# A change to a kernel

A Trainium2 kernel in Tile. Each change is traced through the code before it is run; then its result is given, and at the end why.

## The inputs

From the reference program:

~~~python
kernel_name = 'mk_decoder_preln_d1_seqx_r4_23ee3c'
~~~

The reference program's inputs, by name, type and shape:

~~~text
x: float32 [4, 512, 512]
ctx_512: float32 [4, 512, 128]
L0_attn_weight_qkv: float32 [3072, 512]
L0_attn_weight_proj: float32 [512, 2048]
L0_ffn_gate_w: float32 [8, 512]
L0_ffn_w1: float32 [8, 352, 512]
L0_ffn_w2: float32 [8, 352, 512]
L0_ffn_w3: float32 [8, 512, 352]
L0_ffn_sw1: float32 [704, 512]
L0_ffn_sw2: float32 [704, 512]
L0_ffn_sw3: float32 [512, 704]
~~~

## The kernel

This version passes the check below. Parts that the changes do not touch are left out, as marked.

~~~python
from contextlib import ExitStack
import concourse.bass as bass
import concourse.tile as tile
from concourse import mybir
from concourse.masks import make_causal_mask, make_identity
from concourse._compat import with_exitstack
F32 = mybir.dt.float32
BF16 = mybir.dt.bfloat16
AF = mybir.ActivationFunctionType
ALU = mybir.AluOpType
AX = mybir.AxisListType
PSUM = bass.MemoryType.PSUM
P = 128
B, S, HID = 4, 512, 512
NT = S // P
NC = HID // P
NKV, QPG, D = 4, 4, 128
XKV, XG, XD = 8, 4, 16
E, I = 8, 352
IS = 2 * I
# ... lines 21 to 26 stand in the diff
MASK = -3.0e38
@with_exitstack
def decoder_kernel(
    ctx: ExitStack,
# ... lines 31 to 43 left out
):
    nc = tc.nc
    const = ctx.enter_context(tc.tile_pool(name="const", bufs=1))
    xpool = ctx.enter_context(tc.tile_pool(name="xpool", bufs=1))
    small = ctx.enter_context(tc.tile_pool(name="small", bufs=4))
    ident = const.tile([P, P], F32, tag="ident", name="ident")
# ... lines 50 to 55 left out
    nc.gpsimd.affine_select(
# ... lines 57 to 59 left out
        fill=0.0,
        base=0,
        pattern=[[1, P]],
# ... lines 63 to 65 left out
    nc.gpsimd.iota(
        column,
        pattern=[[1, P]],
# ... lines 69 to 72 left out
    back = const.tile([P, TT], F32, tag="back", name="back")
    nc.gpsimd.iota(
        back,
        pattern=[[1, TT]],
        base=-TT,
# ... lines 78 to 80 left out
    rownum = const.tile([P, 1], F32, tag="rownum", name="rownum")
    nc.gpsimd.iota(
        rownum,
        pattern=[[0, 1]],
        base=0,
# ... lines 86 to 103 stand in the diff
    )
    mhalf = const.tile([P, NT], F32, tag="mhalf", name="mhalf")
    nc.gpsimd.memset(mhalf, -0.5)
    before = const.tile([P, E, E], F32, tag="before", name="before")
    nc.gpsimd.memset(before, 1.0)
    nc.gpsimd.affine_select(
        out=before,
        in_=before,
        compare_op=ALU.is_gt,
        fill=0.0,
        base=0,
        pattern=[[1, E], [-1, E]],
        channel_multiplier=0,
    )
    pinned_mm, pinned = True, False
# ... lines 119 to 131 left out
    xb = [xpool.tile([P, NT, HID], F32, tag=f"x{b}", name=f"x{b}") for b in range(B)]
    def norm_parts(b, dst, vector, gpsimd, engine):
        mv = small.tile([P, NT, 2], F32, tag="mv", name=f"mv{b}")
        def moments(s):
            st = small.tile([P, 6], F32, tag="st", name=f"st{b}_{s}")
            vector.bn_stats(st, xb[b][:, s, :])
            vector.bn_aggr(mv[:, s, :], st)
        rstd = small.tile([P, NT], F32, tag="rstd", name=f"rstd{b}")
# ... lines 140 to 158 stand in the diff
    late_pj = ctx.enter_context(ExitStack())
    pj = late_pj.enter_context(tc.tile_pool(name="proj", bufs=1, side="right"))
    late_wp = ctx.enter_context(ExitStack())
    wp = late_wp.enter_context(tc.tile_pool(name="wattn", bufs=1))
# ... lines 163 to 169 left out
    def five(tag, name, parts=(1,) * 5):
        t = wp.tile([P, 5 * S], F32, tag=tag, name=name)
        ends = [S * sum(parts[:k]) for k in range(len(parts) + 1)]
# ... lines 173 to 191 left out
    def prepare(n):
        b, kv = divmod(n, XKV)
        q, k = heads(cqTs[n % NB]), heads(ckTs[n % NB])
        r = (kv % 2) * 64
        if n >= NB:
            sync.dma_start(q[:, XD, :], rows0)
        for h in range(XG):
            sync.dma_start(
                q[h, 0:XD, :], cxnT[r + h * XD : r + (h + 1) * XD, kv // 2, :]
            )
            sync.dma_start(k[h, 0:XD, :], ctxT[kv * XD : (kv + 1) * XD, :])
    with ExitStack() as ph:
        p2 = ph.enter_context(tc.tile_pool(name="a2", bufs=2))
        ps = ph.enter_context(tc.tile_pool(name="aps", bufs=2, space=PSUM))
# ... lines 206 to 210 left out
        for g in range(NKV):
# ... lines 212 to 216 left out
            wqk.append(t)
            if g == 0:
                for c in range(NC):
                    nc.sync.dma_start(wv[:, c], wqkv_v[:, c, :, (QPG + 1) * D :])
            t = pj.tile([P, QPG, HID], F32, tag=f"wpr{g}", name=f"wpr{g}")
            nc.sync.dma_start(
                t,
                wprojT[g * QPG * D : (g + 1) * QPG * D].rearrange(
                    "(h p) d -> p h d", p=P
                ),
            )
            wpr.append(t)
            if g + 1 < B:
# ... lines 230 to 243 stand in the diff
            xns[0], parts = [], []
            def moments(s):
                st = small.tile([P, 6], F32, tag="st", name=f"fst{s}")
                mv = small.tile([P, 2], F32, tag="fmv", name=f"fmv{s}")
                rstd = small.tile([P, 1], F32, tag="frstd", name=f"frstd{s}")
                vector.bn_stats(st, xb[0][:, s, :])
                vector.bn_aggr(mv, st)
                vector.tensor_scalar(rstd, mv[:, 1:2], EPS, None, ALU.add)
                nc.gpsimd.tensor_tensor(rstd, rstd, mhalf[:, 0:1], ALU.pow)
# ... lines 253 to 259 stand in the diff
                xns[0].append(xn)
# ... lines 261 to 272 stand in the diff
        def product(name, operands, done):
            held = []
            def job(k, lhsT, rhs):
                if k == 0:
                    held.append(ps.tile([P, S], F32, tag="mm", name=name))
                tensor.matmul(
                    held[0], lhsT=lhsT, rhs=rhs, start=k == 0, stop=k == len(operands) - 1
                )
                if k == len(operands) - 1:
                    done(held[0])
            return [
                lambda k=k, o=o: job(k, *(o() if callable(o) else o))
# ... lines 285 to 296 stand in the diff
                        (
                            xnTs[b][:, c, s * P : (s + 1) * P],
                            wv[:, c].rearrange("p g d -> p (g d)"),
                        )
                        for c in range(NC)
                    ],
# ... lines 303 to 308 stand in the diff
                    kT = p2.tile([P, S], F32, tag="kT", name=f"kT{b}_{g}")
                    nc.scalar.copy(kT, t)
                    kTs[b, g] = kT
                else:
                    qT = p2.tile([P, S], F32, tag="qT", name=f"qT{b}_{g}_{h}", bufs=3)
                    nc.scalar.mul(qT, t, QSCALE)
                    qTs[b, g, h] = qT
            return product(
                f"pq{b}_{g}_{h}",
                [(wqk[g][:, c, h * D : (h + 1) * D], xnTs[b][:, c, :]) for c in range(NC)],
                done,
            )
        def output(b, g):
            jobs = []
            for s in range(NT if b < B - 1 else 1):
                xs = xb[b][:, s, :]
                jobs += product(
                    f"pj{b}_{g}_{s}",
                    [
                        (outs[b, g][h][:, s * P : (s + 1) * P], wpr[g][:, h, :])
                        for h in range(QPG)
                    ],
                    lambda t, xs=xs: nc.vector.tensor_tensor(xs, t, xs, ALU.add),
                )
            return jobs
# ... lines 334 to 340 stand in the diff
                n = (i + 1) * P
                sc = ps.tile([P, S], F32, tag="sc", name=f"sc{b}_{g}_{h}_{i}")
                tensor.matmul(
                    sc[:, :n], lhsT=qT[:, i * P : n], rhs=kT[:, :n], start=True, stop=True
                )
                nc.vector.tensor_tensor(
                    sc[:, i * P : n], sc[:, i * P : n], maskf, ALU.add
                )
                nc.vector.tensor_reduce(
# ... lines 350 to 356 stand in the diff
                    accum_out=sm[:, i : i + 1],
                )
# ... lines 359 to 410 stand in the diff
                turn_tokens(s, xns[B][s], t)
        def claim_queries():
            nonlocal cqTs
# ... lines 414 to 418 left out
        def claim_values():
            nonlocal rows0, rows1
            *some, t = five("wqk2", "cv", (2, 2, 1))
            vpad.extend(v.rearrange("p (s k d) -> p s k d", s=NT, k=XKV) for v in some)
# ... lines 423 to 438 left out
        early = {
# ... lines 440 to 447 left out
            (3, 1): [lambda: clear_values(0), ones],
            (3, 2): [lambda: clear_values(1)],
            (3, 3): [lambda: pad_values(0)],
# ... lines 451 to 526 stand in the diff
    gate = fpool.tile([P, NC, E], F32, tag="gate", name="gate")
    HALF = P // 2
    late_sh = ctx.enter_context(ExitStack())
    def open_shared():
        nonlocal sh, sw12, swl, sw3, hT
        sh = late_sh.enter_context(tc.tile_pool(name="shared", bufs=1, side="right"))
        sw12 = sh.tile([P, NC, 2, IS - HALF], F32, tag="sw12", name="sw12")
        swl = sh.tile([P, NC, 2, HALF], F32, tag="swl", name="swl")
        sw3 = sh.tile([P, NI, HID], F32, tag="sw3", name="sw3")
        hT = [sh.tile([P, S], F32, tag=f"hT{j}", name=f"shT{j}") for j in range(NI)]
        w12 = [w.rearrange("(c p) i -> p c i", p=P) for w in (sw1T, sw2T)]
        moves = []
        for j in range(NI - 1):
            cols = slice(j * P, (j + 1) * P)
# ... lines 541 to 548 left out
    def group(jobs, bank, name, operands, done):
        held = []
        for k, (lhsT, rhs) in enumerate(operands):
            def job(k=k, lhsT=lhsT, rhs=rhs):
                if k == 0:
                    held.append(bank(name))
                tensor.matmul(
                    held[0], lhsT=lhsT, rhs=rhs, start=k == 0, stop=k == len(operands) - 1
                )
                if k == len(operands) - 1:
                    done(held[0])
# ... lines 560 to 567 left out
    def shared_jobs(b, bank):
        jobs = []
        fn = fnTs[b]
        for j in range(NI - 1):
            sl = []
            def gate_(t, j=j, sl=sl):
                sl.append(sh.tile([P, S], F32, tag="sl", name=f"sl{b}_{j}", bufs=2))
# ... lines 575 to 589 left out
        def both(t):
            sl = sh.tile([P, S], F32, tag="sl", name=f"sl{b}_l", bufs=2)
# ... lines 592 to 617 left out
        return jobs
    with ExitStack() as ph:
        p1 = ph.enter_context(tc.tile_pool(name="c1", bufs=1))
        p2 = ph.enter_context(tc.tile_pool(name="c2", bufs=2))
        ps = ph.enter_context(tc.tile_pool(name="cps", bufs=1, space=PSUM))
        NU = B * XKV
        xn, *more = five("wqk3", "cxn", (4, 1))
        xn = xn.rearrange("p (s d) -> p s d", s=NT)
        for b in range(2, B):
            more.append(p1.tile([P, S], F32, tag=f"ctx{b}", name=f"ctx{b}"))
        for b in range(1, B):
            load_context(b, more[b - 1])
        sync.dma_start(gate, gateT.rearrange("(c p) e -> p c e", p=P))
        def single(name):
# ... lines 632 to 637 stand in the diff
                lambda s=s: turn_tokens(s, xn[:, s, :], single(f"tx{b}_{s}"))
                for s in range(NT)
            ]
        nmxs = {}
        def row_maxima(n, step, mm, tag="s1"):
            q, k = cqTs[n % NB], ckTs[n % NB]
            s, gp = divmod(step, 2)
            if step == 0:
                nmxs[n] = p2.tile([P, NT, XG], F32, tag="nmx", name=f"cnmx{n}")
            scs = [
                ps.tile([P, S], F32, tag=tag, name=f"s1_{n}_{step}_{i}", bufs=3)
# ... lines 649 to 680 left out
        def weights(n, step, mm, tag="s2"):
            q, k = cqTs[n % NB], ckTs[n % NB]
            t, gp = step // 2, 1 - step % 2
            scs = [
                ps.tile([P, S], F32, tag=tag, name=f"s2_{n}_{step}_{i}", bufs=3)
# ... lines 686 to 716 left out
        def take(n, po):
# ... lines 718 to 720 left out
        def add_heads(n, oT):
            b, kv = divmod(n, XKV)
            t = single(f"to{n}")
            for s in range(NT):
                tensor.transpose(quarter(t, s), oT[:, s * P : (s + 1) * P], ident)
            t = t.rearrange("p (s g d) -> p s g d", s=NT, d=32)
            rs = p2.tile([P, NT, XG], F32, tag="rs", name=f"crs{n}")
            vector.reciprocal(rs, t[:, :, :, XD])
            o = p2.tile([P, NT, XG, XD], F32, tag="o", name=f"co{n}")
            vector.tensor_tensor(
                o,
                t[:, :, :, 0:XD],
                rs.unsqueeze(3).to_broadcast([P, NT, XG, XD]),
                ALU.mult,
            )
            xs = xb[b][:, :, kv * 64 : (kv + 1) * 64]
            gpsimd.tensor_tensor(xs, xs, o.rearrange("p s g d -> p s (g d)"), ALU.add)
        def route(b):
# ... lines 739 to 744 stand in the diff
                t = single(f"tf{b}_{s}")
                for c in range(NC):
                    tensor.transpose(quarter(t, c), xn[:, s, c * P : (c + 1) * P], ident)
                scalar.copy(
                    fnTs[b][:, :, s * P : (s + 1) * P],
                    t.rearrange("p (c d) -> p c d", c=NC),
                )
                if s == NT - 1:
                    sync.dma_start(
                        normed[b * S : (b + 1) * S].rearrange("(s p) d -> p s d", p=P), xn
                    )
            return parts, [lambda s=s: tokens(s) for s in range(NT)]
        def logits(b, bank, then):
            held = []
            def part(s):
                if s == 0:
                    t = bank(f"lg{b}")[:, 0 : NT * E]
                    held.append(t.rearrange("p (s e) -> p s e", e=E))
                for c in range(NC):
                    tensor.matmul(
                        held[0][:, s, :],
                        lhsT=fnTs[b][:, c, s * P : (s + 1) * P],
                        rhs=gate[:, c, :],
                        start=c == 0,
                        stop=c == NC - 1,
                    )
                if s == NT - 1:
                    then(held[0])
            return [lambda s=s: part(s) for s in range(NT)]
# ... lines 774 to 782 stand in the diff
            def exp():
                vector.tensor_reduce(mx, lg, AX.X, ALU.max)
                vector.tensor_tensor(
                    pb, lg, mx.unsqueeze(2).to_broadcast([P, NT, E]), ALU.subtract
                )
                scalar.activation(pb, pb, AF.Exp)
            def divide():
                vector.tensor_reduce(mx, pb, AX.X, ALU.add)
                vector.reciprocal(mx, mx)
                vector.tensor_tensor(
                    pb, pb, mx.unsqueeze(2).to_broadcast([P, NT, E]), ALU.mult
                )
                vector.tensor_copy(probs[:, these, :], pb)
# ... lines 796 to 798 left out
            def count():
# ... lines 800 to 809 left out
        def bank(name):
            tag = "fill" if busy else spare[0]
            spare.append(spare.pop(0))
            return ps.tile([P, S], F32, tag=tag, name=name, bufs=3 if tag == "s2" else 1)
        jobs, fill, po, last, oT = [], [], None, None, None
# ... lines 815 to 832 left out
        moments, turn = [], []
        pinned = True
# ... lines 835 to 839 left out
        for i in range(0, LAG, 2):
            n, step = divmod(i, 8)
            mm = []
# ... lines 843 to 850 left out
        for i in range(LAG, NU * 8):
            n, step = divmod(i, 8)
            m, mstep = divmod(i - LAG, 8)
            whole = step % 2 == 0
# ... lines 855 to 884 left out
                nextpo = ps.tile([P, S], F32, tag="po", name=f"cpo{m}")
# ... lines 886 to 890 left out
            if oT is not None and mstep == 4:
                add_heads(*oT)
                if oT[0] % XKV == XKV - 1:
                    b = oT[0] // XKV
                    parts, tokens = route(b)
# ... lines 896 to 909 left out
        for i in range(NU * 8 - LAG, NU * 8, 2):
            m, mstep = divmod(i, 8)
            mm = []
# ... lines 913 to 920 left out
            if mstep == 0:
                po = ps.tile([P, S], F32, tag="po", name=f"cpo{m}")
            last = (m, po, ws[1] + ws[0], mstep // 2)
# ... lines 924 to 933 left out
        parts, tokens = route(B - 1)
# ... lines 935 to 939 left out
        parts = logits(B - 1, single, lambda lg: chosen.extend(choose(B - 1, lg)))
# ... lines 941 to 949 left out
        pinned = pinned_mm = False
    late_wp.close()
    wall = ctx.enter_context(tc.tile_pool(name="wall", bufs=1))
    w1all = wall.tile([P, E, NC, I], F32, tag="w1all", name="w1all")
    w2all = wall.tile([P, E, NC, I], F32, tag="w2all", name="w2all")
    slots, gains = [], []
    with ExitStack() as ph:
        ps = ph.enter_context(tc.tile_pool(name="dps", bufs=1, space=PSUM))
        pd = ph.enter_context(ExitStack())
        p2 = pd.enter_context(tc.tile_pool(name="d2", bufs=1))
# ... lines 960 to 963 left out
        for d in range(1, TT):
            nc.tensor.matmul(
                pos[:, d:, :],
                lhsT=ones16,
                rhs=sel[:, : TT - d, :],
                start=False,
                stop=d == TT - 1,
            )
        tot = ps.tile([P, E], F32, tag="tot", name="tot")
        for d in range(TT):
            nc.tensor.matmul(
                tot, lhsT=ones16, rhs=sel[:, d, :], start=d == 0, stop=d == TT - 1
# ... lines 976 to 982 stand in the diff
        ahead = p2.tile([P, E, E], F32, tag="ahead", name="ahead")
        nc.vector.tensor_tensor(
            ahead, before, ntile.unsqueeze(1).to_broadcast([P, E, E]), ALU.mult
        )
        first = p2.tile([P, E], F32, tag="first", name="first")
        nc.vector.tensor_reduce(first, ahead, AX.X, ALU.add)
        end = p2.tile([P, E], F32, tag="end", name="end")
# ... lines 990 to 999 stand in the diff
        slot = p2.tile([P, TT, E], F32, tag="slot", name="slot")
        nc.vector.tensor_tensor(
            slot, pos, first.unsqueeze(1).to_broadcast([P, TT, E]), ALU.add
        )
        for k in range(2):
            mine = p2.tile([P, TT, E], F32, tag="mine", name=f"mine{k}")
            nc.vector.scalar_tensor_tensor(
                mine, ranks, float(k), slot, ALU.is_equal, ALU.mult
            )
            at = p2.tile([P, TT], F32, tag="at", name=f"at{k}")
            nc.vector.tensor_reduce(at, mine, AX.X, ALU.add)
            t = fpool.tile([P, TT], I32, tag=f"slots{k}", name=f"slots{k}")
            nc.vector.tensor_copy(t, at)
# ... lines 1013 to 1016 left out
            t = fpool.tile([P, TT], F32, tag=f"gains{k}", name=f"gains{k}")
            nc.vector.tensor_reduce(t, mine, AX.X, ALU.add)
            gains.append(t)
        TT2 = 2 * TT
        both = p2.tile([P, TT2], I32, tag="both", name="both")
        for k in range(2):
            nc.vector.tensor_copy(both[:, k * TT : (k + 1) * TT], slots[k])
        parts = []
        for op, value in ((ALU.bitwise_and, P - 1), (ALU.arith_shift_right, 7)):
            i = p2.tile([P, TT2], I32, tag=f"i{value}", name=f"i{value}")
            nc.vector.tensor_scalar(i, both, value, None, op)
            f = p2.tile([P, TT2], F32, tag=f"f{value}", name=f"f{value}")
            nc.vector.tensor_copy(f, i)
# ... lines 1030 to 1036 stand in the diff
            in_tile = p2.tile([P, TT, NTILE], BF16, tag="in_tile", name=f"in_tile{k}")
# ... lines 1038 to 1044 stand in the diff
            nc.vector.tensor_tensor(
                at_place,
                column.unsqueeze(1).to_broadcast([P, TT, P]),
                place[:, half].unsqueeze(2).to_broadcast([P, TT, P]),
                ALU.is_equal,
            )
            nc.vector.tensor_scalar(nums[:, :, 0], in_tile, rownum, None, ALU.mult)
            nc.vector.tensor_tensor(
                nums[:, :, 1],
                in_tile,
                back.unsqueeze(2).to_broadcast([P, TT, NTILE]),
                ALU.mult,
# ... lines 1057 to 1093 left out
        def gather_rows(t):
            xg = rx.tile([P, HID], F32, tag="xg", name=f"xg{t}", bufs=4)
            nc.gpsimd.indirect_dma_start(
                out=xg,
                out_offset=None,
                in_=normed,
                in_offset=bass.IndirectOffsetOnAxis(ap=picked[:, t : t + 1], axis=0),
            )
            xgs[t] = xg
        def turn_rows(t, ps, bufs=2):
            xT = rx.tile([P, NC, P], F32, tag="xT", name=f"xT{t}")
            bank = ps.tile([P, NC, P], F32, tag="t", name=f"xt{t}", bufs=bufs)
            for c in range(NC):
                tensor.transpose(bank[:, c, :], xgs[t][:, c * P : (c + 1) * P], ident)
            nc.scalar.copy(xT, bank)
            xTs[t] = xT
        jobs = shared_jobs(
            B - 1, lambda name: ps.tile([P, S], F32, tag="fill", name=name, bufs=4)
        )
        for job in jobs[:-12]:
# ... lines 1114 to 1119 left out
        for job in jobs[-12:]:
            job()
    late_sh.close()
    rows = out.rearrange("b s d -> (b s) d")
    with ExitStack() as ph:
        wl = ph.enter_context(tc.tile_pool(name="wall3", bufs=1, side="right"))
        p2 = ph.enter_context(tc.tile_pool(name="r2", bufs=2))
        ps = ph.enter_context(tc.tile_pool(name="rps", bufs=2, space=PSUM))
# ... lines 1128 to 1133 left out
        def owner_of(t):
            loads, (e,) = nc.values_load_multi_w_load_instructions(
                owner[0:1, t : t + 1],
                engines=[mybir.EngineType.PE],
                min_val=0,
                max_val=E - 1,
                skip_runtime_bounds_check_because="a count of at most E - 1 by its minimum",
                bass_reorder=False,
            )
            for i in loads:
                tc.keep_in_program_order(i)
            return e
        def project(t, e, w, tag):
            h = ps.tile([P, I], F32, tag=tag, name=f"{tag}_{t}")
            for c in range(NC):
                tensor.matmul(
                    h,
                    lhsT=xTs[t][:, c, :],
                    rhs=w[:, e, c, :],
                    start=c == 0,
                    stop=c == NC - 1,
                )
            return h
        def turn_hidden(t, hm):
            ht = ps.tile([P, len(IC), P], F32, tag="ht", name=f"ht{t}", bufs=1)
            for ic, (i0, m) in enumerate(IC):
                tensor.transpose(ht[:m, ic, :], hm[:, i0 : i0 + m], ident)
            hT = p2.tile([P, len(IC), P], F32, tag="hT", name=f"hT{t}")
            nc.vector.tensor_copy(hT[:, 0:2, :], ht[:, 0:2, :])
            nc.vector.tensor_copy(hT[: I - 256, 2, :], ht[: I - 256, 2, :])
            return hT
        def leave(t, e, hT):
            y = ps.tile([P, HID], F32, tag="y", name=f"y{t}", bufs=1)
            for ic, (_, m) in enumerate(IC):
                tensor.matmul(
                    y,
                    lhsT=hT[:m, ic, :],
                    rhs=w3all[:m, e, ic, :],
                    start=ic == 0,
                    stop=ic == len(IC) - 1,
                )
            yo = p2.tile([P, HID], F32, tag="yo", name=f"yo{t}")
            nc.scalar.activation(yo, y, AF.Copy, scale=gain[:, t : t + 1])
            nc.gpsimd.indirect_dma_start(
                out=rows,
                out_offset=bass.IndirectOffsetOnAxis(ap=picked[:, t : t + 1], axis=0),
                in_=yo,
                in_offset=None,
                bounds_check=B * S - 1,
                oob_is_err=False,
                compute_op=ALU.add,
            )
# ... lines 1186 to 1193 stand in the diff
            sl = p2.tile([P, I], F32, tag="sl", name=f"sl{t}")
            nc.scalar.activation(sl, h1, AF.Silu)
# ... lines 1196 to 1202 stand in the diff
            nc.vector.tensor_tensor(hm, h2, sl, ALU.mult)
            late.append((t, e, hm))
            turned += [(u, o, turn_hidden(u, hm)) for u, o, hm in now[1:]]
            for some in turned:
                leave(*some)
# ... lines 1208 to 1213 stand in the diff
    L0_attn_weight_qkv,
    L0_attn_weight_proj,
    L0_ffn_gate_w,
    L0_ffn_w1,
# ... lines 1218 to 1222 left out
):
# ... lines 1224 to 1241 left out
    for name, a in laid.items():
        a = np.ascontiguousarray(a)
        arrays[f"in_{name}"] = a
        args.append(
            nc.dram_tensor(
# ... lines 1247 to 1249 left out
    args.append(nc.dram_tensor("out_0", (B, S, HID), F32, kind="ExternalOutput").ap())
# ... lines 1251 to 1254 left out
~~~

## The check

Each version is built for the chip and then run in the instruction-level simulator with its race detector on. The run must end, and the outputs must be finite and agree with the reference within bounds. A version can fail by a data race, a semaphore race, a deadlock, NaN or inf, wrong values, a read of memory that it has not written, or a refusal by the build. The simulator fills memory that was never written with NaN and refuses most reads of bytes that still belong to an earlier tile. Tile gives a tile its slot at its first write; tiles of one tag take their slots in the order in which the code first writes them, while other ready work may be reordered; a deadlock over slots is found when the kernel is built.

## Change 1, to the kernel above

~~~diff
--- before.py
+++ after.py
@@ -21,6 +21,7 @@
 NI = -(-IS // P)
 TT = B * NT
 NTILE = (2 * B * S + E * (P - 1)) // P
+COMMON = NTILE - 2
 I32 = mybir.dt.int32
 IC = [(0, 128), (128, 128), (256, 96)]
 EPS = 1e-5
@@ -86,18 +87,18 @@
         channel_multiplier=1,
         allow_small_or_imprecise_dtypes=True,
     )
-    mults = const.tile([P, E, TT], F32, tag="mults", name="mults")
+    mults = const.tile([P, TT], F32, tag="mults", name="mults")
     nc.gpsimd.iota(
         mults,
-        pattern=[[0, E], [P, TT]],
+        pattern=[[P, TT]],
         base=0,
         channel_multiplier=0,
         allow_small_or_imprecise_dtypes=True,
     )
-    tileno = const.tile([P, NTILE, E], F32, tag="tileno", name="tileno")
+    tileno = const.tile([P, NTILE], F32, tag="tileno", name="tileno")
     nc.gpsimd.iota(
         tileno,
-        pattern=[[1, NTILE], [0, E]],
+        pattern=[[1, NTILE]],
         base=0,
         channel_multiplier=0,
         allow_small_or_imprecise_dtypes=True,
@@ -140,19 +141,23 @@
         def scale():
             vector.tensor_scalar(rstd, mv[:, :, 1], EPS, None, ALU.add)
             gpsimd.tensor_tensor(rstd, rstd, mhalf, ALU.pow)
-        def apply():
-            for s in range(NT):
-                engine.tensor_scalar(
-                    dst(s),
-                    xb[b][:, s, :],
-                    mv[:, s, 0:1],
-                    rstd[:, s : s + 1],
-                    ALU.subtract,
-                    ALU.mult,
-                )
-        return [lambda s=s: moments(s) for s in range(NT)] + [scale, apply]
+        def apply(s):
+            engine.tensor_scalar(
+                dst(s),
+                xb[b][:, s, :],
+                mv[:, s, 0:1],
+                rstd[:, s : s + 1],
+                ALU.subtract,
+                ALU.mult,
+            )
+        return (
+            [lambda s=s: moments(s) for s in range(NT)]
+            + [scale]
+            + [lambda s=s: apply(s) for s in range(NT)]
+        )
     QSCALE = float(1.0 / D**0.5)
-    OFF = [0, 128, 384, 768]
+    Q = 32
+    CELL = [0, 4, 7, 9]
     fpool = ctx.enter_context(tc.tile_pool(name="ffn", bufs=1))
     dram = ctx.enter_context(tc.tile_pool(name="dram", bufs=1, space=bass.MemoryType.DRAM))
     normed = dram.tile([B * S + 1, HID], F32, tag="normed", name="normed")
@@ -230,14 +235,11 @@
                 nc.sync.dma_start(
                     xb[g + 1], x[g + 1].rearrange("(s p) d -> p s d", p=P)
                 )
-        xns, xnTs, vs, kTs, qTs, outs = {}, {}, {}, {}, {}, {}
+        xns, xnTs, vs, v4s, kTs, qTs, turned, outs = {}, {}, {}, {}, {}, {}, {}, {}
         def norm(b, name):
+            xns[b] = []
             def inputs(s):
-                if s == 0:
-                    xns[b] = [
-                        p2.tile([P, HID], F32, tag="xn", name=f"{name}_{s}", bufs=4)
-                        for s in range(NT)
-                    ]
+                xns[b].append(p2.tile([P, HID], F32, tag="xn", name=f"{name}_{s}"))
                 return xns[b][s]
             return norm_parts(b % B, inputs, vector, nc.gpsimd, vector)
         def norm_first():
@@ -253,7 +255,7 @@
                 parts.append((mv, rstd))
             def apply(s):
                 mv, rstd = parts[s]
-                xn = p2.tile([P, HID], F32, tag="xn", name=f"xn0_{s}", bufs=4)
+                xn = p2.tile([P, HID], F32, tag="xn", name=f"xn0_{s}")
                 vector.tensor_scalar(
                     xn, xb[0][:, s, :], mv[:, 0:1], rstd, ALU.subtract, ALU.mult
                 )
@@ -261,12 +263,13 @@
             moments(0)
             for s in range(1, NT):
                 moments(s)
-                apply(s - 1)
-            apply(NT - 1)
+                if s < NT - 1:
+                    apply(s - 1)
+            return apply
         def turn(b, s):
             if s == 0:
                 xnTs[b] = p2.tile([P, NC, S], F32, tag="xnT", name=f"xnT{b}", bufs=1)
-            t = ps.tile([P, NC, P], F32, tag="t", name=f"xt{b}_{s}")
+            t = ps.tile([P, NC, P], F32, tag="mm", name=f"xt{b}_{s}")
             for c in range(NC):
                 tensor.transpose(t[:, c, :], xns[b][s][:, c * P : (c + 1) * P], ident)
             nc.scalar.copy(xnTs[b][:, :, s * P : (s + 1) * P], t)
@@ -285,12 +288,17 @@
                 for k, o in enumerate(operands)
             ]
         def values(b):
-            jobs, vs[b] = [], {}
+            jobs = []
+            vs[b] = dram.tile([NKV, Q, S // Q, D], F32, tag=f"vs{b}", name=f"vs{b}")
             for s in range(NT):
                 def done(t, s=s):
-                    v = p2.tile([P, NKV, D], F32, tag="v", name=f"v{b}_{s}", bufs=5)
-                    nc.scalar.copy(v.rearrange("p g d -> p (g d)"), t)
-                    vs[b][s] = v
+                    v = p2.tile([P, HID], F32, tag="xn", name=f"v{b}_{s}")
+                    nc.scalar.copy(v, t)
+                    for k in range(P // Q):
+                        nc.sync.dma_start(
+                            vs[b][:, :, s * (P // Q) + k, :].rearrange("g r d -> r g d"),
+                            v[k * Q : (k + 1) * Q].rearrange("r (g d) -> r g d", g=NKV),
+                        )
                 jobs += product(
                     f"pv{b}_{s}",
                     [
@@ -303,6 +311,11 @@
                     done,
                 )
             return jobs
+        def spread(b, g):
+            v4 = p2.tile([P, S // Q, D], F32, tag="v4", name=f"v4_{b}_{g}", bufs=1)
+            for a in range(P // Q):
+                nc.sync.dma_start(v4[a * Q : (a + 1) * Q], vs[b][g])
+            v4s[b, g] = v4
         def project(b, g, h):
             def done(t):
                 if h == QPG:
@@ -334,7 +347,16 @@
         def scores(u):
             b, g, h = u
             qT, kT = qTs.pop(u), kTs[b, g]
-            pr = p2.tile([P, 10 * P], F32, tag="pr", name=f"pr{b}_{g}_{h}")
+            pr = [
+                p2.tile(
+                    [P, (i + 1) * P],
+                    F32,
+                    tag=f"pr{i}",
+                    name=f"pr{b}_{g}_{h}_{i}",
+                    bufs=PRB[i],
+                )
+                for i in range(NT)
+            ]
             nmx = small.tile([P, NT], F32, tag="nmx", name=f"nmx{b}_{g}_{h}")
             sm = small.tile([P, NT], F32, tag="sm", name=f"sm{b}_{g}_{h}")
             def part(i):
@@ -350,7 +372,7 @@
                     nmx[:, i : i + 1], sc[:, :n], AX.X, ALU.max, negate=True
                 )
                 nc.scalar.activation(
-                    pr[:, OFF[i] : OFF[i] + n],
+                    pr[i],
                     sc[:, :n],
                     AF.Exp,
                     bias=nmx[:, i : i + 1],
@@ -359,52 +381,66 @@
             def divide():
                 rs = small.tile([P, NT], F32, tag="rs", name=f"rs{b}_{g}_{h}")
                 vector.reciprocal(rs, sm)
-                for j in range(NT):
-                    w = pr[:, OFF[j] : OFF[j] + (j + 1) * P]
-                    nc.vector.tensor_scalar(w, w, rs[:, j : j + 1], None, ALU.mult)
-            return pr, [lambda i=i: part(i) for i in range(NT)], divide
-        def attend(u, pr):
-            b, g, h = u
-            prT = p2.tile([P, NT, S], F32, tag="prT", name=f"prT{b}_{g}_{h}", bufs=1)
-            def part(i):
-                t = ps.tile([P, NC, P], F32, tag="t", name=f"tp{b}_{g}_{h}_{i}")
-                for j in range(i + 1):
-                    tensor.transpose(
-                        t[:, j, :], pr[:, OFF[i] + j * P : OFF[i] + (j + 1) * P], ident
+                for i in range(NT):
+                    vector.tensor_scalar(pr[i], pr[i], rs[:, i : i + 1], None, ALU.mult)
+            def turn_blocks():
+                if h == 0:
+                    turned[b, g] = p2.tile(
+                        [P, QPG, 10, P], F32, tag="prT", name=f"prT{b}_{g}", bufs=1
                     )
-                copy = nc.scalar.copy if i == 1 else nc.vector.tensor_copy
-                copy(prT[:, : i + 1, i * P : (i + 1) * P], t[:, : i + 1, :])
-            def last():
-                po = ps.tile([P, S], F32, tag="po", name=f"po{b}_{g}_{h}")
-                for j in range(NT):
+                to = turned[b, g][:, h]
+                for i in range(NT):
+                    for j in range(0, i + 1, 2):
+                        c = CELL[j] + i - j
+                        n = min(2, i + 1 - j)
+                        step = 3 if j == 0 else 1
+                        vector.transpose(
+                            to[:, c : c + step * (n - 1) + 1 : step, :],
+                            pr[i][:, j * P : (j + n) * P],
+                        )
+            return [lambda i=i: part(i) for i in range(NT)], divide, turn_blocks
+        def attend(b, g):
+            w, v4 = turned.pop((b, g)), v4s.pop((b, g))
+            po = ps.tile([P, P // Q, QPG, NT, Q], F32, tag="po", name=f"po{b}_{g}", bufs=1)
+            for n in range(S // Q):
+                j, k = divmod(n, P // Q)
+                for a in range(P // Q):
+                    rows = slice(a * Q, (a + 1) * Q)
                     tensor.matmul(
-                        po[:, j * P :],
-                        lhsT=vs[b][j][:, g, :],
-                        rhs=prT[:, j, j * P :],
-                        start=j == 0,
-                        stop=j == NT - 1,
+                        po[:, a, :, j:, :],
+                        lhsT=v4[rows, n, :],
+                        rhs=w[rows, :, CELL[j] : CELL[j] + NT - j, k * Q : (k + 1) * Q],
+                        start=n == 0,
+                        stop=n == S // Q - 1,
                     )
+            for h in range(QPG):
                 o = pj.tile([P, S], F32, tag="oT", name=f"oT{b}_{g}_{h}", bufs=NKV * QPG)
-                nc.scalar.copy(o, po)
+                nc.scalar.copy(
+                    o.rearrange("p (i a r) -> p a i r", i=NT, r=Q), po[:, :, h]
+                )
                 outs.setdefault((b, g), []).append(o)
-            return [lambda i=i: part(i) for i in range(NT)] + [last]
         units = [(b, g, h) for b in range(B) for g in range(NKV) for h in range(QPG)]
         pinned = True
-        norm_first()
+        apply = norm_first()
         pinned = False
-        idle = ps.tile([P, S], F32, tag="po", name="idle")
+        idle = ps.tile([P, P // Q, QPG, NT, Q], F32, tag="po", name="idle", bufs=1)
+        idle = idle[:, 0].rearrange("p h i r -> p (h i r)")
         def keep_busy(count):
             for _ in range(count):
                 tensor.transpose(idle[:, 0:P], ident, ident)
         for s, count in enumerate((20, 8, 9, 4)):
             keep_busy(count)
             turn(0, s)
+            if s + 2 < NT:
+                pinned = True
+                apply(s + 2)
+                pinned = False
         keep_busy(5)
         for job in project(0, 0, QPG) + project(0, 0, 0):
             job()
-        waiting, ahead, held, norms = values(0), [], None, []
+        waiting, ahead, norms = values(0), [], []
         def enter_tile(s):
-            t = ps.tile([P, S], F32, tag="t", name=f"tx0_{s}")
+            t = ps.tile([P, S], F32, tag="mm", name=f"tx0_{s}")
             if s < 0:
                 turn_context(0, t)
             else:
@@ -451,76 +487,75 @@
         }
         for _ in range(2):
             waiting.pop(0)()
-        for n, u in enumerate(units + [None]):
-            between, turns = [lambda: None] * NT, []
-            take = 4 if u is not None else len(waiting)
-            vals = []
-            if u is not None:
-                b, g, h = u
-                pr, between, divide = scores(u)
-                if (b, g) == (0, 0):
-                    take = (6, 8, 0, 0)[h]
-                elif h == QPG - 1 and g < NKV - 1 and n > 12:
-                    take = 0
-                if b > 0 and (g, h) == (0, 0):
-                    vals = values(b)
-                    waiting[:0] = vals[:NC]
-                    del vals[:NC]
-                if b == B - 1 and g * QPG + h > 10:
-                    turns = [(lambda s: lambda: enter_tile(s))(g * QPG + h - 12)]
-                if (g, h) == (1, 0):
-                    norms = norm(b + 1, f"xn{b + 1}")
-                if h + 1 < QPG:
-                    ahead = project(b, g, h + 1)
-                elif g + 1 < NKV:
-                    ahead = project(b, g + 1, QPG) + project(b, g + 1, 0)
-                elif b + 1 < B:
-                    turns = [lambda s=s: turn(b + 1, s) for s in range(NT)]
-            room = [1, 1, 1, 1, 1, 1, 0, 2] if held else [1, 1, 1, 1, 0, 0, 0, 0]
-            total = min(take, len(waiting)) + len(ahead) + (8 if turns and b + 1 < B else 0)
-            for k in (1, 2, 0, 3, 7, 5, 4) * 2:
-                room[k] += sum(room) < total
-            for k in (5, 4, 0, 3, 2, 1) * 2:
-                room[k] -= sum(room) > total and room[k] > 0
-            steps = attend(*held) if held else []
-            for k in range(2 * NT):
-                if k < NT:
-                    between[k]()
-                    if turns:
-                        turns.pop(0)()
-                        if not turns and b + 1 < B:
-                            ahead = project(b + 1, 0, QPG) + project(b + 1, 0, 0)
-                elif steps:
-                    steps.pop(0)()
-                for _ in range(room[k]):
-                    late = k == NT - 1 and g == NKV - 1 and h == QPG - 1 and ahead
-                    some = waiting if late and waiting else ahead or waiting
-                    if some:
-                        some.pop(0)()
-            for job in ahead:
-                job()
-            ahead = []
-            for step in steps:
-                step()
-            if u is not None:
-                pinned = True
-                divide()
-                if norms:
-                    norms.pop(0)()
-                pinned = False
-                if b == B - 1:
-                    for job in early.get((g, h), []):
-                        job()
-            else:
-                prepare(0)
-            if held:
-                b_, g_, h_ = held[0]
-                if h_ == QPG - 1 and (b_, g_) != (B - 1, NKV - 1):
-                    waiting += output(b_, g_)
-            for job in vals:
-                job()
-            held = (u, pr) if u is not None else None
-        assert not waiting
+        PRB = [2, 2, 1, 1]
+        LAST = (2, 3, 3, 2)
+        def quota(b, g, h):
+            if b == 0:
+                return ((5, 5, 4, 0) if g == 0 else (3, 5, 5, 3))[h]
+            if b < B - 1 or g == 0:
+                return ((3, 7, 6, 4) if g == 0 else (3, 6, 6, 4))[h]
+            return LAST[h]
+        for n, u in enumerate(units):
+            b, g, h = u
+            between, divide, turn_blocks = scores(u)
+            turns = []
+            if b > 0 and (g, h) == (0, 0):
+                waiting[:0] = values(b)
+            if b == B - 1 and g * QPG + h > 10:
+                turns = [(lambda s: lambda: enter_tile(s))(g * QPG + h - 12)]
+            if (g, h) == (1, 0):
+                norms = norm(b + 1, f"xn{b + 1}")
+            if h + 1 < QPG:
+                ahead = project(b, g, h + 1)
+            elif g + 1 < NKV:
+                ahead = project(b, g + 1, QPG) + project(b, g + 1, 0)
+            elif b + 1 < B:
+                turns = [lambda s=s: turn(b + 1, s) for s in range(NT)]
+            whole = len(turns) == NT
+            some = waiting[: quota(b, g, h)]
+            del waiting[: len(some)]
+            def fill(count):
+                for _ in range(count):
+                    if whole and some or not ahead:
+                        jobs = some
+                    else:
+                        jobs = ahead
+                    if jobs:
+                        jobs.pop(0)()
+            for k in range(NT):
+                between[k]()
+                if turns:
+                    turns.pop(0)()
+                    if whole and 0 < k < NT - 1:
+                        pinned = True
+                        norms.pop(0)()
+                        pinned = False
+                    if whole and not turns:
+                        ahead = project(b + 1, 0, QPG) + project(b + 1, 0, 0)
+                if not whole or k == NT - 1:
+                    fill(1)
+            if h == 0 and n > 0:
+                b_, g_, _ = units[n - 1]
+                attend(b_, g_)
+                waiting += output(b_, g_)
+                if g > 0:
+                    spread(b, g)
+            fill(len(ahead) + len(some))
+            pinned = True
+            divide()
+            turn_blocks()
+            if len(norms) > 2 or norms and b == B - 1 and g * QPG + h > 12:
+                norms.pop(0)()
+            pinned = False
+            if (g, h) == (0, 2):
+                spread(b, 0)
+            if b == B - 1:
+                for job in early.get((g, h), []):
+                    job()
+        for job in waiting:
+            job()
+        prepare(0)
+        attend(B - 1, NKV - 1)
         last_outs = [outs[B - 1, g] for g in range(NKV)]
     probs = fpool.tile([P, TT, E], F32, tag="probs", name="probs")
     ranks = fpool.tile([P, TT, E], F32, tag="ranks", name="ranks")
@@ -632,6 +667,8 @@
             return ps.tile([P, S], F32, tag="s1", name=name, bufs=3)
         def enter(b):
             parts = norm_parts(b, lambda s: xn[:, s, :], vector, gpsimd, gpsimd)
+            apply = parts[NT + 1 :]
+            parts[NT + 1 :] = [lambda: [job() for job in apply]]
             return parts + [lambda: pad_values(b)], [
                 lambda: turn_context(b, single(f"tc{b}"))
             ] + [
@@ -739,6 +776,8 @@
             parts = norm_parts(
                 b, lambda s: xn[:, s, :], vector, gpsimd, vector if b == B - 1 else gpsimd
             )
+            apply = parts[NT + 1 :]
+            parts[NT + 1 :] = [lambda: [job() for job in apply]]
             def tokens(s):
                 if s == 0:
                     fnTs[b] = sh.tile([P, NC, S], F32, tag="fnT", name=f"fnT{b}")
@@ -774,9 +813,9 @@
         def choose(b, lg):
             full = [P, NT, E, E]
             mx = small.tile([P, NT], F32, tag="gmx", name=f"gmx{b}")
-            pb = small.tile([P, NT, E], F32, tag="pb", name=f"pb{b}")
-            gt = small.tile(full, F32, tag="gt", name=f"gt{b}", bufs=1)
-            ge = small.tile(full, F32, tag="ge", name=f"ge{b}", bufs=1)
+            pb = p1.tile([P, NT, E], F32, tag="pb", name=f"pb{b}", bufs=2)
+            gt = p1.tile(full, F32, tag="gt", name=f"gt{b}")
+            ge = p1.tile(full, F32, tag="ge", name=f"ge{b}")
             mine = pb.unsqueeze(3).to_broadcast(full)
             theirs = pb.unsqueeze(2).to_broadcast(full)
             these = slice(b * NT, (b + 1) * NT)
@@ -976,7 +1015,10 @@
             )
         full = p2.tile([P, E, TT], F32, tag="full", name="full")
         nc.vector.tensor_tensor(
-            full, tot.unsqueeze(2).to_broadcast([P, E, TT]), mults, ALU.is_gt
+            full,
+            tot.unsqueeze(2).to_broadcast([P, E, TT]),
+            mults.unsqueeze(1).to_broadcast([P, E, TT]),
+            ALU.is_gt,
         )
         ntile = p2.tile([P, E], F32, tag="ntile", name="ntile")
         nc.vector.tensor_reduce(ntile, full, AX.X, ALU.add)
@@ -990,10 +1032,15 @@
         nc.vector.tensor_tensor(end, first, ntile, ALU.add)
         past = p2.tile([P, NTILE, E], F32, tag="past", name="past")
         nc.vector.tensor_tensor(
-            past, tileno, end.unsqueeze(1).to_broadcast([P, NTILE, E]), ALU.is_ge
+            past,
+            tileno.unsqueeze(2).to_broadcast([P, NTILE, E]),
+            end.unsqueeze(1).to_broadcast([P, NTILE, E]),
+            ALU.is_ge,
         )
         whose = p2.tile([P, NTILE], F32, tag="whose", name="whose")
         nc.vector.tensor_reduce(whose, past, AX.X, ALU.add)
+        whole = fpool.tile([P, NTILE], I32, tag="whole", name="whole")
+        nc.vector.tensor_copy(whole, whose)
         owner = fpool.tile([P, NTILE], I32, tag="owner", name="owner")
         nc.vector.tensor_scalar(owner, whose, float(E - 1), None, ALU.min)
         nc.vector.tensor_scalar(first, first, float(P), None, ALU.mult)
@@ -1030,7 +1077,6 @@
             parts.append(f)
         place, tile_ = parts
         pick = ps.tile([P, 5, NTILE], F32, tag="pick", name="pick")
-        tiles = tileno[:, :, 0]
         for k in range(2):
             half = slice(k * TT, (k + 1) * TT)
             at_place = p2.tile([P, TT, P], BF16, tag="at_place", name=f"at_place{k}")
@@ -1038,7 +1084,7 @@
             nums = p2.tile([P, TT, 5, NTILE], BF16, tag="nums", name=f"nums{k}")
             nc.vector.tensor_tensor(
                 in_tile,
-                tiles.unsqueeze(1).to_broadcast([P, TT, NTILE]),
+                tileno.unsqueeze(1).to_broadcast([P, TT, NTILE]),
                 tile_[:, half].unsqueeze(2).to_broadcast([P, TT, NTILE]),
                 ALU.is_equal,
             )
@@ -1186,8 +1232,8 @@
         BEHIND = 4
         pinned_mm = True
         late = []
-        for t in range(NTILE):
-            if t + 3 < NTILE:
+        for t in range(COMMON):
+            if t + 3 < COMMON:
                 gather_rows(t + 3)
             e = owner_of(t)
             h1 = project(t, e, w1all, "h1")
@@ -1196,7 +1242,7 @@
             count = 0 if t < BEHIND else 2 if len(late) > 1 and t % 4 == 0 and t > 8 else 1
             now, late = late[:count], late[count:]
             turned = [(u, o, turn_hidden(u, hm)) for u, o, hm in now[:1]]
-            if 1 < t + 1 < NTILE:
+            if 1 < t + 1 < COMMON:
                 turn_rows(t + 1, ps)
             h2 = project(t, e, w2all, "h2")
             hm = p2.tile([P, I], F32, tag="hm", name=f"hm{t}", bufs=BEHIND + 2)
@@ -1208,6 +1254,32 @@
         for u, o, hm in late:
             leave(u, o, turn_hidden(u, hm))
         pinned_mm = False
+        _, (w,) = nc.values_load_multi_w_load_instructions(
+            whole[0:1, COMMON : COMMON + 1],
+            engines=[
+                mybir.EngineType.PE,
+                mybir.EngineType.Activation,
+                mybir.EngineType.DVE,
+                mybir.EngineType.Pool,
+                mybir.EngineType.SP,
+            ],
+            min_val=0,
+            max_val=E,
+            skip_runtime_bounds_check_because="a count of at most E",
+        )
+        with tc.If(w < E):
+            for t in range(COMMON, NTILE):
+                gather_rows(t)
+            for t in range(COMMON, NTILE):
+                turn_rows(t, ps)
+                e = owner_of(t)
+                h1 = project(t, e, w1all, "h1")
+                sl = p2.tile([P, I], F32, tag="sl", name=f"sl{t}")
+                nc.scalar.activation(sl, h1, AF.Silu)
+                h2 = project(t, e, w2all, "h2")
+                hm = p2.tile([P, I], F32, tag="hm", name=f"hm{t}", bufs=BEHIND + 2)
+                nc.vector.tensor_tensor(hm, h2, sl, ALU.mult)
+                leave(t, e, turn_hidden(t, hm))
 def kernel(
     x,
     ctx_512,
~~~

### Trace

1. Hunks in order.
- `COMMON = NTILE - 2`: NTILE = (4096+1016)//128 = 39, so COMMON = 37.
- `mults` and `tileno` lose their E axis (const pool).
- `norm_parts` returns nine parts: four moments, scale, four applies.
- `OFF` is replaced by `Q`, `CELL`.
- `xn` falls to 2 slots, and `v` moves onto tag `xn`.
- `norm_first` leaves two applies to the caller. `turn` and `enter_tile` move from PSUM tag `t` to `mm`.
- `values` writes DRAM tiles `vs{b}`; `spread` loads `v4`.
- `pr` becomes four tiles, `prT` covers four heads, `vector.transpose` replaces the PE transposes, and `po` is four banks.
- The unit loop is rewritten with quotas.
- `enter`, `route`: the applies are regrouped. `choose`: tiles move to `p1`.
- Routing uses broadcasts and adds `whole`.
- The last two expert tiles go under `tc.If(w < E)`.

2. PSUM in phase a. `mm` takes 2 banks and `sc` 2. `po` is 4·4·4·32 = 2048 fp32 = 8 KiB, 4 banks at `bufs=1`. The total is 8, provided no left-out line uses `t`; the printed users moved. Index `a` steps 512 fp32, so each row tile has its own bank. The Trainium skill's PSUM page warns of different row tiles writing one bank; `po[:, a, :, j:, :]` keeps them apart.

3. Accumulation flags. For each a, n=0 has j=0 and covers 4·4·32 = 512 columns with `start=n == 0`; later n add to i ≥ j. n=5: j=1, k=1, 384 columns. n=15: j=3, k=3, 128 columns. No second start falls in a bank, and every column is written before the copies. The moving size never exceeds 512.

4. Are the transposed blocks where the matmul expects them? CELL = [0,4,7,9]. For i=3, j=0: c=3, n=2, step 3 gives cells 3 and 6, and (j=1, i=3) is 4+2 = 6. For j=2: c=8, n=2, step 1 gives 8 and 9, and (3,3) is 9. For i=0: cell 0. For i=1: 1 and 4. For i=2: 2 and 5, then 7. All ten are filled once. The rhs slices `CELL[j] : CELL[j] + NT - j` are 0-3, 4-6, 7-8, 9.

5. The VectorE transpose works on independent 32×32 blocks, as the Trainium skill's VectorE page states. So partition a·32+kk, column k·32+r holds the weight of query i·128+a·32+r and key j·128+k·32+kk. `v4[rows, n, :]` must hold key n·32+kk. `values` writes row k·32+r of tile s to `vs[g, r, 4s+k]`, key 128s+32k+r; `spread` copies this to each of four partition groups. They match. The copy `"p (i a r) -> p a i r"` puts query i·128+a·32+r back. Output [P,n,128] against input [P,n·128] has equal counts and block order; whether the builder wants equal shapes is not shown and leaves a small doubt.

6. Is all of V in DRAM when `spread(b, 0)` runs at (0,2)? `values` makes 16 jobs. b=0: 2 popped early, then 5+5+4 = 14. b=1..3: put at the front, then 3+7+6 = 16. `fill(len(ahead) + len(some))` runs every taken job first. DRAM tiles are Tile's, so the loads wait for the writes.

7. Could `v4` or `prT`, one slot each, wedge? At (1,0): `attend(b,0)`, then `spread(b,1)`, then `turn_blocks` writes the new `prT`. `spread(b,0)` follows `attend(b-1,3)`, issued at (b,0,0). Each release precedes the next first write. `pr2` and `pr3` with one slot: this unit's `turn_blocks` reads them before the next `part(2)`.

8. Two `xn` slots. b=0: apply 0 and 1, turn 0, apply 2, turn 1, apply 3, turns 2 and 3. Later b: nine parts, popped while more than two remain, so units 4 to 10 of the group pop seven and leave applies 2 and 3. At (3,3): turn 0; turn 1, apply 2; turn 2, apply 3; turn 3. Each apply finds its slot's reader issued. For b=3: `enter_tile(0)` at unit 12; tile 1 then apply 2 at 13; tile 2 then apply 3 at 14; tile 3 at 15. The `v` tiles finish at (0,2), before the next batch's first apply.

9. Two `mm` slots: can three tiles be open? A product from `waiting` may span units and hold one slot. `ahead` is drained each unit, so a `turn` takes the second; in a whole unit `ahead` is set only after the last turn, and `some` goes first. `enter_tile` runs at k=0 before `fill(1)`. At most two are open, so this is no cycle.

10. `oT` has 16 slots, four per attend. Queue sizes: after b=0 three jobs remain; after b=1, six; after b=2, nine, all of `output(2,2)`. In b=3, (0,0)-(0,3) take 16 values and four of those; with `output(2,3)` 21 remain. `attend(3,2)` at unit 12 needs the (2,2) slots; 2+8+2+8+2 = 22 jobs have been taken since unit 4, past the five needed. `attend(3,3)` comes after the drain loop. `norm(4)` reads `xb[0]` at (3,1,0), long after `output(0,3)` was drained in b=1.

11. Space. Before: pr 10, prT 8, xn 8, v 10 = 36 KiB. After: pr 1+2+1.5+2 = 6.5, prT 20, v4 8, xn 4 = 38.5 KiB. Removed elsewhere: mults 448 B, tileno 1092 B, gt and ge 2048 B, pb 512 B = 4100 B; `whole` adds 156 B. The net is 2560+156−4100 < 0, so phase a does not grow.

12. Operands: `mults.unsqueeze(1)` and `tileno.unsqueeze(2)` are zero-step reads with the former values; `tot` is the only PSUM input. K=32 operands start at partitions 0/32/64/96 on both sides, as the Trainium skill's TensorE page requires. `pb`, `gt`, `ge` live inside phase c, where `choose` runs. Whether left-out lines still name `tiles` or `OFF` is not visible.

13. The regrouped applies close over a per-call local `apply`, and only `norm`'s caller pops them singly.

14. Conditional tiles. `whose[t]` counts experts with end ≤ t; at 37 it equals E only when no expert owns 37 or later, so skipping loses nothing. `whole` is copied before the minimum clamp, so E is reachable. The loop gathers up to tile 36, and the branch gathers 37 and 38 itself. All five engines load `w`. The scatter-adds in the branch are Tile's DRAM accesses. `keep_in_program_order` within an If rests on unseen builder behaviour.

15. Weighing: indices, quotas, slots and banks agree throughout. The riskiest new access is the row-tiled accumulation into `po`, closed by `po[:, a, :, j:, :]` giving one bank per row tile. Residual risks are the transpose operand shapes and the If body, both at the build. The forecast is a pass.

Verdict before the run: it passes the check (chance of passing: 75 in 100).

### Result

The version deadlocked.

~~~text
DeadlockException: Deadlock detected!
Tile cq_4370 (needed by I-4424, InstMemset from kernel.py::468) is waiting for a slot of tag 'wqk0' of pool 'wattn' (bufs=1); all of that tag's slots are held by wqk0_120.
Tile ck_4668 (needed by I-4721, InstMemset from kernel.py::468) is waiting for a slot of tag 'wqk1' of pool 'wattn' (bufs=1); all of that tag's slots are held by wqk1_133.
Tile cv_4971 (needed by I-4972, InstMemset from kernel.py::460) is waiting for a slot of tag 'wqk2' of pool 'wattn' (bufs=1); all of that tag's slots are held by wqk2_138.
Tile cxn_5245 (needed by I-5248, InstDMACopy from kernel.py::125) is waiting for a slot of tag 'wqk3' of pool 'wattn' (bufs=1); all of that tag's slots are held by wqk3_143.
Tile pq1_0_2_1557 (needed by I-1558, InstMatmult from kernel.py::125) is waiting for a slot of tag 'mm' of pool 'aps' (bufs=2); all of that tag's slots are held by pj0_2_3_1394, pv1_0_1529.
If the tiles on a line above must be live at the same time, raise bufs= for their tag or give some of them another tag.
  line 1323, in kernel: with tile.TileContext(nc) as tc:
~~~

## Trying a fix

The first four lines show tiles queued for `wattn` slots. The last names the fault: `pq1_0_2` needs a third `mm` slot while unfinished `pj0_2_3` and `pv1_0` hold both. Every product in `waiting` has four jobs. For b=0, each of g=1..3 takes 5+5+3 of the 16 output jobs, so batch 1 starts with three jobs left, `pj0_2_3` already open. `waiting[:0] = values(b)` pushes `pv1_0` in front of them, opening a second product before `ahead` needs its own slot. Counts of 6 and 9 repeat this in batches 2 and 3. The repair tried here finishes the open product before the values enter. Inserting values behind it would exceed the 3+7+6 jobs due before `spread(b, 0)`; running the remainder first keeps that quota.

~~~diff
--- before.py
+++ after.py
@@ -501,4 +501,6 @@
             turns = []
             if b > 0 and (g, h) == (0, 0):
+                for _ in range(len(waiting) % NC):
+                    waiting.pop(0)()
                 waiting[:0] = values(b)
             if b == B - 1 and g * QPG + h > 10:
~~~

The remainder modulo four is exactly the open product's tail, so each batch starts with no open product, and `waiting` and `ahead` hold at most one `mm` slot each. Three jobs run early in every batch; all 16 value jobs still precede the spread, and `oT` slots come free no later. No tile grows. Remaining risk is a second fault the deadlock hid: the transpose shapes, the strided `po` access or the conditional tiles. Chance of passing: 77 in 100.

The patched version passed the check.

The run confirms that change 1, with this patch, builds and passes on these inputs; whether the body under `tc.If(w < E)` was executed is not shown, and the patched version was not run on a chip. The patch cures the fault for the check, giving up the spread of three output jobs, now issued before `between[0]()`. The forecast's "each batch starts with no open product" and "in every batch" hold for b=1..3 only: b=0 starts with 14 jobs and `pv0_0` open.

## Why change 1 failed

The rule comes from the code (`bufs=2`) and the message: a tile keeps its slot until its uses end, so with two slots of `mm` a third product cannot start while two are unfinished.

The matmuls that would close either holder come later in the code. The wrapper `tensor` is left out, but `pinned_mm` is True, so they likely cannot move ahead. The `wattn` lines are likely consequences.

The earlier kernel also used `waiting[:0]`, but its `take` was 6+8 after the two early jobs, then 4 or 0 (in the units with four turns 8 waiting jobs ran), so batches 1 to 3 each began with no partly run product in the queue.

On a chip. The build stops while the instructions are being ordered, so no program exists and nothing reaches a chip.

The trace in hindsight. Step 9 went wrong: "A product from `waiting` may span units and hold one slot." It assumed that `waiting` never has more than one started product. That holds while the queue is first in, first out, and `waiting[:0] = values(b)` breaks it.

The facts were already on the page: step 10 counted "after b=0 three jobs remain", and step 6 wrote "put at the front". Step 10's remainders of 3, 6 and 9 recount correctly, but were used only for `oT`. Step 15's claim that quotas and slots agree falls with step 9.

Step 15 placed its residual doubts in the transpose shapes and the If body. The patched version leaves both unchanged and passes.

To carry over. When jobs of multi-step accumulations are inserted at the front of a queue, look for a product already started in the queue. Where every product has the same number of jobs and the queue has so far been first in, first out, the queue length modulo that number shows it. A remainder means a started tile stays open behind the insert, and it must be counted against the tag's slots.
